# A change to a kernel

A Trainium2 kernel in raw Bass. Each change is traced through the code before it is run; then its result is given, and at the end why.

## The inputs

The reference program's inputs, by name, type and shape:

~~~text
x: float32 [4, 512, 128]
ctx_1024: float32 [4, 77, 128]
itok_BxS_0_1023: int32 [4, 512]
itok_BxS2_0_2047: int32 [4, 77]
mask_Bx1xSxS2_if1: int32 [4, 1, 512, 77]
L0_xattn_W_out: float32 [128, 128]
L0_xattn_b_out: float32 [128]
L0_ffn_W1: float32 [8, 128, 512]
L0_ffn_b1: float32 [8, 512]
L0_ffn_W2: float32 [8, 512, 128]
L0_ffn_b2: float32 [8, 128]
L0_ffn_Wr: float32 [128, 8]
L0_ffn_br: float32 [8]
L1_xattn_W_q: float32 [128, 128]
L1_xattn_b_q: float32 [128]
L1_xattn_W_k: float32 [128, 128]
L1_xattn_b_k: float32 [128]
L1_xattn_W_v: float32 [128, 128]
L1_xattn_b_v: float32 [128]
L1_ffn_router_w: float32 [128, 8]
L1_ffn_router_b: float32 [8]
L1_ffn_sw1: float32 [128, 256]
L1_ffn_sb1: float32 [256]
L1_ffn_sw2: float32 [256, 128]
L1_ffn_sb2: float32 [128]
L1_ffn_rw1: float32 [8, 128, 256]
L1_ffn_rb1: float32 [8, 256]
L1_ffn_rw2: float32 [8, 256, 128]
L1_ffn_rb2: float32 [8, 128]
L2_xattn_q1_w: float32 [128, 128]
L2_xattn_q2_w: float32 [128, 128]
L2_xattn_kv1_w: float32 [256, 128]
L2_xattn_kv2_w: float32 [256, 128]
L2_xattn_proj_w: float32 [128, 128]
L2_xattn_proj_b: float32 [128]
L2_xattn_norm_w: float32 [128]
L2_xattn_lambda_1: float32 [1, 16, 1, 1]
L2_xattn_lambda_2: float32 [1, 16, 1, 1]
L2_ffn_Wg: float32 [128, 8]
L2_ffn_bg: float32 [8]
L2_ffn_W1: float32 [8, 128, 512]
L2_ffn_b1: float32 [8, 512]
L2_ffn_W2: float32 [8, 512, 128]
L2_ffn_b2: float32 [8, 128]
L3_xattn_Wqkv: float32 [384, 128]
L3_xattn_Wout: float32 [128, 128]
L3_xattn_b_out: float32 [128]
L3_xattn_Wgate: float32 [128, 128]
L3_xattn_b_gate: float32 [128]
L3_xattn_gamma: float32 [128]
L3_xattn_beta: float32 [128]
L3_ffn_rms_weight: float32 [128]
L3_ffn_gate_w: float32 [8, 128]
L3_ffn_w1: float32 [8, 448, 128]
L3_ffn_w2: float32 [8, 128, 448]
L3_ffn_w3: float32 [8, 448, 128]
~~~

## The kernel

This version passes the check below. Parts that the changes do not touch are left out, as marked.

~~~python
from contextlib import ExitStack
import numpy as np
import concourse.bass as bass
from concourse import mybir
F32 = mybir.dt.float32
F32R = mybir.dt.float32r
I32 = mybir.dt.int32
U32 = mybir.dt.uint32
ALU = mybir.AluOpType
ACT = mybir.ActivationFunctionType
AX = mybir.AxisListType
P = 128
B, S, K, D = 4, 512, 77, 128
NT = B * S // P
TG = S // P
NG = NT // TG
H, HD = 16, D // 16
RG, HR = 4, 4
E = 8
LN_EPS = 1e-5
# ... lines 21 to 36 stand in the diff
NO_ROW = 2 * B * S + 1
REGION = B * S + SLOTS
EARLY = NT - TG
# ... lines 40 to 46 stand in the diff
    ("L2x_q1", D), ("L2x_q2", D), ("L2x_k1", D), ("L2x_v1", D), ("L2x_k2", D), ("L2x_wo", D),
    ("L2x_bo", D), ("L2x_norm", 1), ("L2x_lam1", H), ("L2x_lam2", H),
# ... lines 49 to 56 left out
for _name, _n in PARAMS:
# ... lines 58 to 61 left out
FFNS = {
# ... lines 63 to 68 left out
def build(nc, x_in, par_in, mask_in, w_in, out, sorted_rows_of, sorted_y):
    ctx = ExitStack()
    def sb(name, shape, dt=F32):
        return ctx.enter_context(nc.sbuf_tensor(name, shape, dt))
    def under(name, widths, skip=()):
        with ExitStack() as freed:
            tensors = []
            for i, n in enumerate(widths):
                if i < len(skip) and skip[i]:
                    freed.enter_context(nc.sbuf_tensor(f"{name}_skip{i}", [P, skip[i]], F32))
                tensors.append(freed.enter_context(nc.sbuf_tensor(f"{name}{i}", [P, n], F32R)))
            return tensors
    def plain_sem(name):
        return ctx.enter_context(nc.semaphore(name))
    roles = {}
    class Signal:
        def __init__(self, role, total):
            sm, base = roles.get(role) or (ctx.enter_context(nc.semaphore(role)), 0)
            self.sem, self.base, self.total = sm, base, total
            roles[role] = (sm, base + total)
        def at(self, n):
            return self.base + n
    def sem(name, total=1):
        return Signal(name, total)
    with ctx:
# ... lines 94 to 104 left out
        hT = sb("hT", [P, 2, 4, 512])
# ... lines 106 to 110 left out
        w_halves = under("w_halves", [4 * 512], skip=[4096 + 4 * H * K])[0]
        halves_3 = under("halves_3", [8 * 4 * 112], skip=[(2 * NT + 16) * ROW + 8 * D])[0]
        halves_2 = under("halves_2", [4 * 512], skip=[4 * PACK["L2f"]])[0]
        regB = sb("regB", [P, 11264])
# ... lines 115 to 123 stand in the diff
        v1 = k3T[0:K, :].rearrange("k (b d) -> k b d", b=B)
        bound = regB[:, 0:NT * K].rearrange("p (t k) -> p t k", t=NT)
        stats = sb("stats", [P, NT, 6])
        mv = sb("mv", [P, NT, 2])
        rstd = sb("rstd", [P, 2, NT])
# ... lines 129 to 137 stand in the diff
        ocT = sb("ocT", [P, 2, P])
        attT = sb("attT", [P, 2, P])
        fin = sb("fin", [P, 5, D])
        gin = sb("gin", [P, 2, D])
# ... lines 142 to 170 left out
        gate = sb("gate", [P, 4, NT])
        ctxn = score[0:K, 0, :, :].rearrange("p h k -> p (h k)")[:, 0:B * D].rearrange("p (b d) -> p b d", b=B)
        PS = ctx.enter_context(nc.psum_tensor("PS", [P, 8, 512], F32))
        def pc(name, rows=P):
            at, n = COLUMN[name]
            return par[0:rows, at:at + n]
        ident = pc("ident")
# ... lines 178 to 182 left out
        emptied = {f: plain_sem(f"{f}_rows_emptied") for f in ("L2f", "L3f")}
        stored = plain_sem("stored")
        v_step = plain_sem("vector_step")
        p_step = plain_sem("pool_step")
        a_step = plain_sem("scalar_step")
# ... lines 188 to 191 left out
            def one(self):
                self.n += 1
                return 1
# ... lines 195 to 213 left out
        def sync_program(sp, last_x_done, x_dones, sparse_sync):
# ... lines 215 to 220 left out
            for f in ("L0f", "L1f"):
                if f == "L1f":
                    sp.wait_ge(const_ready, 1)
                    for s in ("L2f", "L3f"):
                        for e in range(E + 1):
                            r0, r1 = e * REGION, min((e + 1) * REGION, SORTED)
                            sp.dma_start(sorted_rows_of[s][r0:r1, :].rearrange("(n p) c -> p n c", p=P),
                                         empty_row[:, :].unsqueeze(1).to_broadcast([P, (r1 - r0) // P, ROW])).then_inc(emptied[s], 16)
                    sp.wait_ge(x_dones[0].sem, x_dones[0].at(NT))
                w1, w3, w2 = views(f)
                rows = FFNS[f]["rows"]
                for i in range(3):
                    e0, e1 = third(f, i)
                    sp.dma_start(w1[:, e0:e1, :], w_in[f][0][:, e0:e1, :]).then_inc(w_loaded[f][i], 16)
                    sp.dma_start(w2[0:rows, e0:e1, :, :], w_in[f][1][:, e0:e1, :, :]).then_inc(w_loaded[f][i], 16)
# ... lines 236 to 240 left out
            sp.wait_ge(stored, 16 * NG)
        kv_first = {}
# ... lines 243 to 249 stand in the diff
            if tag == "L3x":
                kT_ready = sem("keys_rotated")
# ... lines 252 to 257 left out
            ctxT = k1T[:, :] if tag == "L3x" else pc("ctxT")
            def bank(i):
                return i - 1 if tag == "L0x" else 6 + i % 2
# ... lines 261 to 265 left out
            def tensor_keys(pe):
                if first_k:
                    pe.wait_ge(kv_read.sem, kv_read.at(first_k))
# ... lines 269 to 271 left out
            def tensor_values(pe):
                if n_v >= 2:
                    pe.wait_ge(kv_read.sem, kv_read.at(n_v - 1))
# ... lines 275 to 278 left out
            def tensor_blocks(pe, which):
                pe.wait_ge(kv_read.sem, kv_read.at(n_v + 1))
                for i in which:
# ... lines 282 to 294 stand in the diff
                a.wait_ge(kv_psum.sem, kv_psum.at(1))
                nc.scalar.activation(k1T[:, :], PS[:, bank(0), 0:B * K], ACT.Identity, scale=pc("L3x_gamma"),
                                     bias=pc("L3x_beta")).then_inc(kv_read.sem, 1)
# ... lines 298 to 303 left out
            def vector_ctx(v, st):
                for b in range(B):
                    nc.vector.bn_stats(stats[0:K, b, :], pc("ctx", K)[:, b * D:b * D + D]).then_inc(v_step, st.one())
# ... lines 307 to 312 left out
                for b in range(B):
                    nc.vector.tensor_scalar(ctxn[:, b, :], pc("ctx", K)[:, b * D:b * D + D], mv[0:K, b, 0:1],
                                            rs[0:K, 1, b:b + 1], ALU.subtract, ALU.mult).then_inc(v_step, st.one())
                v.wait_ge(v_step, st.n)
                v.sem_inc(c_ready.sem, 1)
            def vector_keys(v, st):
                for i, w in enumerate(keysW):
# ... lines 320 to 324 left out
                    elif tag == "L2x":
                        nc.vector.tensor_copy((k1T, k2T)[i][:, :], src).then_inc(kv_read.sem, 1)
                    else:
                        nc.vector.tensor_tensor((k2T, k3T)[i][:, 0:B * K].rearrange("p (b k) -> p b k", b=B),
                                                src.rearrange("p (b k) -> p b k", b=B),
                                                pc(("cos", "sin")[i])[:, 0:K].unsqueeze(1).to_broadcast([P, B, K]),
                                                ALU.mult).then_inc(kv_read.sem, 1)
                if tag == "L2x":
                    nc.vector.tensor_tensor(lam[:, :], pc("L2x_lam1"), pc("L2x_lam2"), ALU.subtract).then_inc(v_step, st.one())
                    v.wait_ge(v_step, st.n)
                    nc.vector.tensor_scalar(lam[:, :], lam[:, :], 0.1, None, ALU.add).then_inc(v_step, st.one())
                    v.wait_ge(v_step, st.n)
                if tag == "L3x":
                    v.wait_ge(kv_read.sem, kv_read.at(first_k + 2))
                    nc.vector.tensor_tensor(k2T[:, :], k2T[:, :], k3T[:, 0:B * K], ALU.add).then_inc(kT_ready.sem, 1)
            def vector_values(v, st):
# ... lines 341 to 344 left out
                if tag == "L1x":
                    nc.vector.tensor_tensor(v1[:, :, :], PS[0:K, bank(n_v), :].rearrange("k (b d) -> k b d", b=B),
                                            pc("L1x_bv", K).unsqueeze(1).to_broadcast([K, B, D]), ALU.add)\
                        .then_inc(kv_read.sem, 1)
                    return
                for b in range(B):
                    src = (pc("ctx", K) if tag == "L0x" else PS[0:K, bank(n_v), :])[:, b * D:b * D + D]
                    nc.vector.tensor_copy(vaug[:, b, 0:H, 0:HD], src.rearrange("k (h d) -> k h d", h=H))\
                        .then_inc(v_step, st.one())
                v.wait_ge(v_step, st.n)
# ... lines 355 to 372 stand in the diff
                    parts.setdefault(engine, {})[step] = f
            if tag == "L3x":
# ... lines 375 to 393 left out
            return dict(parts=parts, pool=pool_ctx if tag == "L3x" else None, tensor_start=tensor_start,
                        vector_start=vector_start, keysT=keysT, kT_ready=keys_ready or (kT_ready, 1),
                        all_read=(kv_read, total))
        def norm_stage(tag, x_ready, twice=False, post=None, before=None):
# ... lines 398 to 405 left out
            bank = 6 if before == "ffn" else 0 if tag == "L1f" else 4
            taken = {None: 0, "attention": NG - 1, "ffn": NG}[before]
            def vector_functions(v, st):
# ... lines 409 to 423 left out
                def apply(g):
                    v.wait_ge(rstd_ready.sem, rstd_ready.at(g + 1))
                    for t in range(TG * g, TG * g + TG):
                        dst = qa[:, t * D:t * D + D] if twice else xn[:, t, :]
# ... lines 428 to 500 left out
        def proj_stage(tag, xT_ready, ff):
# ... lines 502 to 508 left out
            def bank(i):
                return {"L1x": 2 + i % 2, "L2x": (0 if i < 4 else 4) + i % 2, "L3x": 4 + i % 2}[tag]
# ... lines 511 to 590 left out
        def attention_stage(tag, q_ready, q_per, kv, after_nm, route=None, plain_ready=None):
            kb = kb_of[tag]
            sets = 2 if tag == "L2x" else 1
            units = NT * sets
# ... lines 595 to 597 left out
            kb_ready = sem("kb_ready", 4 * sets)
            scores_ready = sem("scores", units)
            scores_used = sem("scores_used", units)
            to_shift = sem("to_shift", 0 if sets == 2 else units)
            shifted = sem("shifted_2" if sets == 2 else "shifted", units)
            exp_ready = sem("exp", units)
# ... lines 604 to 609 stand in the diff
            oT_ready = sem("oT", NT)
            y_psum = sem("y_psum", NT)
            x_done = sem("x_done", NT)
            att_ready = sem("attended", NT)
            if tag == "L3x":
                aT_ready = sem("attT", NT)
                g_psum = sem("gate_psum", NT)
                g_in = sem("gate_in", NT)
# ... lines 618 to 620 left out
            if tag == "L2x":
                ss_ready = sem("square_sum", NT)
                rms_ready = sem("rms", NT)
            groups = [range(i, min(i + 4, NBLK)) for i in range(0, NBLK, 4)]
            def tile_of(u):
                return u // sets
            lag = 2 if tag == "L3x" else 3
            uses = []
            for u in range(units + lag):
                g = route["logits_group"](u) if route else None
                if u < units:
                    uses += [("exps", 3 * u), ("exps", 3 * u + 1)]
                if g is not None:
                    uses.append(("rows", g))
                if u < units:
                    uses.append(("exps", 3 * u + 2))
                if g is not None:
# ... lines 638 to 643 stand in the diff
            def wait_for_bank(pe, use):
                i = turn_of[use]
                if i < 2:
# ... lines 647 to 653 stand in the diff
            def after_unit(u):
                d = u - (sets - 1) - lag
                return d // sets if d >= 0 and d % sets == 0 else None
            def tensor(pe):
                def scores(u):
                    t, s = tile_of(u), u % sets
                    b = t // TG
                    pe.wait_ge(q_ready.sem, q_ready.at(max(q_per * (b + 1), 4 if tag == "L2x" else 0)))
                    pe.wait_ge(kb_ready.sem, kb_ready.at(2 * sets if b == 0 else 4 * sets))
# ... lines 663 to 671 left out
                def transposes(u, parts=(0, 1, 2)):
                    pe.wait_ge(exp_ready.sem, exp_ready.at(u + 1))
                    for i in parts:
# ... lines 675 to 707 stand in the diff
                    last = nc.tensor.matmul(PS[:, 7, P:2 * P], ocT[:, t % 2, :], pc(f"{tag}_wo"), start=True, stop=True)
                    if tag == "L3x":
                        last = nc.tensor.matmul(PS[:, 7, 2 * P:3 * P], pc("L3x_wo"), ocT[:, t % 2, :],
                                                start=True, stop=True)
# ... lines 712 to 752 stand in the diff
                    r = route["ranks_part"](u) if route else None
# ... lines 754 to 759 stand in the diff
                def maxima(u, between=None):
                    t = tile_of(u)
                    v.wait_ge(scores_ready.sem, scores_ready.at(u + 1))
                    ps = PS[:, 0:RG, 0:HR * K].rearrange("p r (h k) -> p r h k", h=HR)
                    dst = score[:, u % 3, :, :]
                    dst4 = dst.rearrange("p (r h) k -> p r h k", r=RG)
# ... lines 766 to 771 stand in the diff
                        return
                    if tag == "L0x":
                        other, op = bound[:, t, :], ALU.min
                    else:
                        other, op = pc("tbias")[:, (t % TG) * K:(t % TG) * K + K], ALU.add
                    nc.vector.tensor_tensor(dst4, ps, other.unsqueeze(1).unsqueeze(1).to_broadcast([P, RG, HR, K]), op)\
                        .then_inc(scores_used.sem, 1)
                    if between:
                        between()
                    v.wait_ge(scores_used.sem, scores_used.at(u + 1))
# ... lines 782 to 818 stand in the diff
                    if tag == "L3x":
                        v.wait_ge(aT_ready.sem, aT_ready.at(t + 1))
                    elif t >= 2:
                        v.wait_ge(x_done.sem, x_done.at(t - 1))
                    att = gdiff[:, t % 2, :] if tag == "L3x" else fin[:, 2 + t % 2, :]
                    nc.vector.tensor_tensor(att, PS[:, 7, P:2 * P], pc(f"{tag}_bo"), ALU.add).then_inc(att_ready.sem, 1)
                def add_attended(t):
                    v.wait_ge(att_ready.sem, att_ready.at(t + 1))
# ... lines 827 to 833 stand in the diff
                    v.wait_ge(g_tanh.sem, g_tanh.at(t + 1))
# ... lines 835 to 840 left out
                maxima(0)
                maxima(1)
                for u in range(units + lag + (sets == 1)):
                    done = after_unit(u) if u < units + lag else None
# ... lines 845 to 858 stand in the diff
                            add_attended(done)
                    if route:
# ... lines 861 to 868 stand in the diff
                        route["vector_end"](v, st, u, bank_of)
            def scalar(a, st):
                def exps(u):
# ... lines 872 to 875 left out
                def evacuate_oT(t):
                    a.wait_ge(oT_psum.sem, oT_psum.at(t + 1))
                    nc.scalar.activation(ocT[:, t % 2, :], PS[:, 7, 0:P], ACT.Copy if tag != "L2x" else ACT.Identity,
                                         scale=pc("L2x_norm") if tag == "L2x" else 1.0).then_inc(oT_ready.sem, 1)
# ... lines 880 to 883 left out
                def evacuate_pT(u, i):
                    n, width = 3 * u + i, len(groups[i]) * P
                    bank = bank_of(("exps", n))
# ... lines 887 to 899 stand in the diff
                    if tag == "L3x" and u > lag:
                        t = u - lag - 1
                        a.wait_ge(g_in.sem, g_in.at(t + 1))
                        nc.scalar.activation(gin[:, t % 2, :], gin[:, t % 2, :], ACT.Tanh, scale=0.5).then_inc(g_tanh.sem, 1)
# ... lines 904 to 911 left out
                    if u < units:
                        evacuate_pT(u, 1)
                        g = route["logits_group"](u) if route else None
# ... lines 915 to 920 stand in the diff
                                        pc("heads").unsqueeze(1).unsqueeze(3).to_broadcast([P, b1 - b0, HR, K]), ALU.mult)\
                    .then_inc(kb_ready.sem, 1)
            def less_xn(p, t):
                p.wait_ge(att_ready.sem, att_ready.at(t + 1))
                nc.gpsimd.tensor_tensor(gdiff[:, t % 2, :], gdiff[:, t % 2, :], xn[:, t, :], ALU.subtract).then_inc(diff_ready.sem, 1)
            def pool_key_halves(p, st):
                keys, n_keys = kv["kT_ready"]
                p.wait_ge(keys.sem, keys.at(n_keys))
                for s in range(sets):
                    src, (up, low) = kv["keysT"][s], (key_halves[:, s, i, :] for i in range(2))
                    if tag == "L3x":
                        nc.gpsimd.tensor_scalar(low, src, float(HD) ** -0.5, None, ALU.mult).then_inc(p_step, st.one())
# ... lines 933 to 936 left out
                    nc.gpsimd.tensor_tensor(low, src, up, ALU.subtract).then_inc(p_step, st.one())
# ... lines 938 to 946 left out
            def pool(p, st):
# ... lines 948 to 952 left out
                for t in range(NT):
# ... lines 954 to 956 left out
                    if sets == 1:
                        shift(t)
                        if tag == "L3x" and t >= 4:
                            less_xn(p, t - 4)
                    g, left = divmod(t - 9, TG)
                    if tag == "L0x" and left == 0 and 0 <= g < NG - 2:
                        after_nm["pool_group"](p, g)
                    if tag == "L2x":
                        p.wait_ge(ss_ready.sem, ss_ready.at(t + 1))
# ... lines 966 to 979 left out
        def single_stage(tag, q_ready, kv, after_nm):
# ... lines 981 to 984 left out
            pT_ready = sem("pT", B)
            o_psum = sem("o_psum", B)
# ... lines 987 to 1041 left out
            def scalar(a, st):
                def exps(b):
# ... lines 1044 to 1081 left out
                        nc.tensor.matmul(PS[:, 7, i * P:i * P + P], pc("before"), oh, start=True, stop=True)
# ... lines 1083 to 1244 left out
        def sparse_route(tag, x_ready):
            late = NG - 1
            parts = {"L2f": [(0, 12), (12, 16)], "L3f": [(0, 8), (8, 12), (12, 16)]}[tag]
            rows, sorted_x = sorted_rows[tag], sorted_rows_of[tag]
# ... lines 1249 to 1256 left out
            ranks_psum = sem("ranks", len(parts))
            ranks_read = sem("ranks_read", len(parts))
# ... lines 1259 to 1263 left out
            gap_ready = sem("gate_gap", 1)
            exp_ready = sem("gate_exp", 1)
            gates_ready = sem("gates", 1)
            scattered = sem("rows_scattered", 16 * 2 * NT)
            first_unit = {"L2f": 2 * TG, "L3f": TG}[tag]
            stats_unit = {"L2f": 10, "L3f": 6}[tag]
            def group_at(u, after):
                g, left = divmod(u - stats_unit - after, first_unit)
                return g if left == 0 and 0 <= g < late else None
            def logits_group(u):
                return group_at(u, 1)
# ... lines 1275 to 1296 left out
                nc.tensor.matmul(place, pc("before"), onehots[:, :, t0:t1, :], start=True, stop=False)
# ... lines 1298 to 1302 left out
                    nc.tensor.matmul(within, pc("before"), onehots[:, :, t0:t1, :], start=True, stop=False)
# ... lines 1304 to 1329 left out
                    nc.vector.tensor_scalar(rows[:, 0, t, 0:D], X[:, t, :], mv[:, t, 0:1], rstd[:, 1 if tag == "L3f" else 0, t:t + 1],
                                            ALU.subtract, ALU.mult).then_inc(rows_ready.sem, 1)
# ... lines 1332 to 1430 left out
            def pool_tile(p, st, t):
                g, left = divmod(t - (8 if tag == "L3f" else 3), TG)
# ... lines 1433 to 1456 left out
            def late_vector(v, st):
# ... lines 1458 to 1464 left out
                total = PS[:, 3, 0:2 * E].rearrange("p (a e) -> p a e", a=2)
# ... lines 1466 to 1476 left out
                sums = compared[:, 0:(E + 1) * E].rearrange("p (e k) -> p e k", e=E + 1)
# ... lines 1478 to 1529 left out
            return dict(logits_group=logits_group, ranks_part=ranks_part, rows_read=rows_read, logits_read=logits_read,
                        ranks_read=ranks_read, tensor_rows=tensor_rows, tensor_logits=tensor_logits, tensor_ranks=tensor_ranks,
# ... lines 1532 to 1534 left out
        def sparse_stage(tag, ro, kv=None, after_nm=None, keys=None):
# ... lines 1536 to 1541 left out
            chunks, rows, act, gated = c["chunks"], c["rows"], c["act"], c["gated"]
# ... lines 1543 to 1570 left out
            def second(i):
# ... lines 1572 to 1617 left out
            def tensor(pe):
# ... lines 1619 to 1625 left out
                def hidden(i):
# ... lines 1627 to 1630 left out
                    for k in range(chunks):
# ... lines 1632 to 1634 left out
                        for m in range(mats):
                            w_up, w_low_half = (halves[:, i % 2, m, u, k * rows:(k + 1) * rows] for u in range(2))
                            dst = PS[0:rows, 3 * m + n % 3, 0:SLOTS]
# ... lines 1638 to 1807 left out
        def ffn_stage(tag, nm, ro, kv=None, after_nm=None):
# ... lines 1809 to 1815 left out
            n_e, chunks, rows, gated = c["experts"], c["chunks"], c["rows"], c["gated"]
# ... lines 1817 to 1827 left out
            def tensor(pe):
                if tag == "L0f":
                    pe.wait_ge(par_in_2, 16)
                def hidden(n):
# ... lines 1832 to 1838 left out
                    for k in range(chunks):
# ... lines 1840 to 1842 left out
                        for m in range(2 if gated else 1):
                            w_up, w_low = (halves[:, e % 2, m, u, k * rows:(k + 1) * rows] for u in range(2))
                            dst = PS[0:rows, 2 * m + i % banks, :]
# ... lines 1846 to 1898 left out
            def vector(v, st):
                def gate(n, ks=range(chunks)):
# ... lines 1901 to 1964 left out
                        hidden_read=(h_ready, steps * chunks), sums_read=(y_used, TG * steps))
# ... lines 1966 to 1973 stand in the diff
            v.wait_ge(v_step, st.n)
# ... lines 1975 to 1984 left out
        stages.append(dict(vector=constants_vector, pool=constants_pool))
# ... lines 1986 to 1990 left out
        stages.append(dict(tensor=tensor_start))
        def after(sm, base=0):
# ... lines 1993 to 2001 left out
        for layer in range(4):
# ... lines 2003 to 2013 left out
            else:
# ... lines 2015 to 2027 left out
                if layer >= 2:
                    route_x = {}
                    route = sparse_route(f"L{layer}f", lambda v, t, r=route_x: r["ready"](v, t))
# ... lines 2031 to 2056 left out
        def _(sp):
            sync_program(sp, final, x_dones, sparse_syncs)
        @block.tensor
        def _(pe):
# ... lines 2061 to 2064 left out
        def _(v):
# ... lines 2066 to 2073 left out
        def _(a):
# ... lines 2075 to 2079 left out
        def _(p):
# ... lines 2081 to 2084 left out
def bilinear(n_in, n_out):
# ... lines 2086 to 2088 left out
    at = (np.arange(n_out, dtype=np.float64) + 0.5) * inv - 0.5
    x = np.abs(at[None, :] - np.arange(n_in, dtype=np.float64)[:, None]) / kernel_scale
    w = np.maximum(0.0, 1.0 - x)
    total = w.sum(axis=0, keepdims=True)
# ... lines 2093 to 2095 left out
def tables():
# ... lines 2097 to 2101 left out
    half = HD // 2
    inv = (1.0 / np.float32(10000.0) ** (np.arange(0, HD, 2, dtype=np.float32) / np.float32(HD))).astype(np.float32)
    ang = (np.arange(S, dtype=np.float32)[:, None] * inv[None, :]).astype(np.float32).astype(np.float64)
    d = np.arange(P) % HD
# ... lines 2106 to 2113 stand in the diff
                iota=np.tile(np.arange(E), (P, 1)), thresholds=np.tile(SLOTS * np.arange(E), (P, E)),
                earlier=np.tile((np.arange(E)[None, :] < np.arange(E + 1)[:, None]).reshape(1, -1), (P, 1)),
                tile_number=np.tile(np.arange(TILES), (P, 1)), region_start=np.tile(REGION * np.arange(E), (P, 1)),
# ... lines 2117 to 2119 left out
def kernel(**inp):
# ... lines 2121 to 2129 left out
    ctx = a["ctx_1024"]
# ... lines 2131 to 2134 left out
    p.update(
        ctxT=ctx.transpose(2, 0, 1).reshape(D, B * K), ctx=ctx.transpose(1, 0, 2).reshape(K, B * D),
        L0x_wo=a["L0_xattn_W_out"].T, L0x_bo=row(a["L0_xattn_b_out"]),
# ... lines 2138 to 2152 left out
    for name, (at, n) in COLUMN.items():
        v = np.asarray(p[name], np.float32)
        pack[:v.shape[0], at:at + n] = v
    def first(w):
        return np.ascontiguousarray(w.transpose(1, 0, 2))
    def second(w, n):
# ... lines 2159 to 2162 left out
        at = 0
# ... lines 2164 to 2188 left out
    sorted_rows_of = {f: nc.dram_tensor(f"{f}_sorted_x", (SORTED, ROW), F32).ap() for f in ("L2f", "L3f")}
# ... lines 2190 to 2195 left out
~~~

## The check

Each version is built for the chip and then run in the instruction-level simulator with its race detector on. The run must end, and the outputs must be finite and agree with the reference within bounds. A version can fail by a data race, a semaphore race, a deadlock, NaN or inf, wrong values, a read of memory that it has not written, or a refusal by the build. The simulator fills memory that was never written with NaN and refuses most reads of bytes that still belong to an earlier tile.

## Change 1, to the kernel above

~~~diff
--- before.py
+++ after.py
@@ -21,16 +21,19 @@
 RMS_EPS = 1e-6
 CAPACITY = 615
 NEG = -1.0e20
-NBLK = -(-H * K // P)
-BLOCKS = []
-for _j in range(NBLK):
-    _n = min(P, H * K - _j * P)
-    _h = _j * P // K
-    BLOCKS.append((_h, (_j * P + _n - 1) // K - _h + 1, _n))
+TRIO = 3
+NTRIO = -(-H // TRIO)
+BW = -(-TRIO * K // 2)
+FIRST_HALF = [TRIO * K * g for g in range(NTRIO)]
+SECOND_HALF = [TRIO * K * (g + 1) - BW for g in range(NTRIO - 1)]
+BLOCKS = [(g, FIRST_HALF[g], 0) for g in range(4)] + [(g, SECOND_HALF[g], 1) for g in range(4)]
+BLOCKS += [(4, FIRST_HALF[4], 0), (5, H * K - BW, 0), (4, SECOND_HALF[4], 1)]
+NBLK = len(BLOCKS)
 VW = HD + 1
-NHM = 3 * (NBLK - 1) + BLOCKS[-1][1]
-VB = 12
-VB_COLUMNS = [min(VB, NHM - i) for i in range(0, NHM, VB)]
+TW = TRIO * VW
+HP = NTRIO * TRIO
+VB = 4
+NVB = -(-NBLK // VB)
 SLOTS = 256
 TILES = 2 * B * S // SLOTS + E - 1
 ROW = D + 1
@@ -40,7 +43,7 @@
 SPARE_TILES = TILES - 2 * B * S // SLOTS
 SORTED = E * REGION + SPARE_TILES * SLOTS
 PARAMS = [
-    ("ident", 128), ("heads", HR), ("hmask", NHM), ("wrap", K + P), ("ctxT", B * K), ("ctx", B * D), ("L0x_wo", D), ("L0x_bo", D),
+    ("ident", 128), ("heads", HR), ("hmask", NBLK * TW), ("wrap", K + P), ("ctxT", B * K), ("ctx", B * D), ("L0x_wo", D), ("L0x_bo", D),
     ("iota", E), ("L0f_wr", E), ("L0f_br", E), ("L0f_b1", 32), ("L0f_b2", D),
     ("L1x_wq", D), ("L1x_wk", D), ("L1x_wv", D), ("L1x_bq", 1), ("L1x_bk", 1), ("L1x_bv", D),
     ("L1f_wr", E), ("L1f_br", E), ("L1f_b1", 18), ("L1f_b2", D),
@@ -115,9 +118,9 @@
         kb_of = {tag: kb[:, :].rearrange("p (s n) -> p s n", s=s)[:, :, 0:2 * B * HR * K].rearrange("p s (u b h k) -> p s u b h k", u=2, h=HR, k=K)
                  for tag, s, kb in (("L0x", 1, kb_0), ("L2x", 2, kb_2), ("L3x", 1, kb_3))}
         halves_of = {"L0x": regB[:, NT * K:4096], "L2x": regA[:, 2 * NT * ROW:], "L3x": regB[:, 4 * PACK["L2f"] + 4 * 512:]}
-        vaug = sb("vaug", [K, B, H + 1, VW])
-        vblk = sb("vblk", [P, B, NHM * VW])
-        vfull = sb("vfull", [P, B, H * VW])
+        vaug = sb("vaug", [K, B, HP, VW])
+        vblk = sb("vblk", [P, B, NBLK, 32])
+        sums = sb("sums", [P, 2, P])
         k1T = sb("k1T", [P, B * K])
         k2T = sb("k2T", [P, B * K])
         k3T = sb("k3T", [P, B * D])
@@ -129,9 +132,10 @@
         vare = sb("vare", [P, 2, NT])
         mhalf = sb("mhalf", [P, NT])
         mx = sb("mx", [P, 3, H])
-        rec = sb("rec", [P, 2, H])
+        rec = sb("rec", [P, 2, HP])
         lam = sb("lam", [P, H])
-        oc = sb("oc", [P, 2, D])
+        oc = sb("oc", [P, 2, HP * HD])
+        second = sb("second", [P, HP * HD])
         oc2 = sb("oc2", [P, 2, D])
         oss = sb("oss", [P, 2])
         osr = sb("osr", [P, 2])
@@ -243,7 +247,7 @@
         def kv_stage(tag):
             multi = tag != "L1x"
             first_k, n_v, first_vb = {"L0x": (0, 0, 1), "L1x": (0, 1, 2), "L2x": (0, 2, 3), "L3x": (1, 3, 4)}[tag]
-            total = first_vb + (len(VB_COLUMNS) if multi else 0)
+            total = first_vb + (NVB if multi else 0)
             in_psum = total - (tag == "L0x")
             kv_psum = sem("kv_psum", in_psum)
             kv_read = sem("kv_read", total)
@@ -282,13 +286,12 @@
                     n = first_vb + i
                     if n >= 2 and tag != "L0x":
                         pe.wait_ge(kv_read.sem, kv_read.at(n - 1))
-                    dst = PS[:, bank(n), 0:B * VB * VW].rearrange("p (b c) -> p b c", b=B)
-                    for j in range(4 * i, min(4 * i + 4, NBLK)):
-                        h0, at = BLOCKS[j][0], j * P % K
-                        w = min(3, NHM - 3 * j)
-                        last = nc.tensor.matmul(dst[:, :, 3 * (j % 4) * VW:(3 * (j % 4) + w) * VW],
-                                                pc("wrap", K)[:, at:at + P],
-                                                vaug[:, :, h0:h0 + w, :].rearrange("k b n w -> k b (n w)"),
+                    dst = PS[0:BW, bank(n), 0:B * VB * TW].rearrange("p (b c) -> p b c", b=B)
+                    for j in range(VB * i, min(VB * i + VB, NBLK)):
+                        g, first, _ = BLOCKS[j]
+                        last = nc.tensor.matmul(dst[:, :, j % VB * TW:(j % VB + 1) * TW],
+                                                pc("wrap", K)[:, first % K:first % K + BW],
+                                                vaug[:, :, TRIO * g:TRIO * (g + 1), :].rearrange("k b n w -> k b (n w)"),
                                                 start=True, stop=True)
                     last.then_inc(kv_psum.sem, 1)
             def scalar_ctx(a, st):
@@ -355,18 +358,12 @@
                 v.sem_inc(kv_read.sem, 1)
             def vector_blocks(v, st, which):
                 for i in which:
-                    n, width = first_vb + i, VB_COLUMNS[i]
+                    n, j0, j1 = first_vb + i, VB * i, min(VB * i + VB, NBLK)
                     v.wait_ge(kv_psum.sem, kv_psum.at(in_psum - total + n + 1))
-                    by_block = PS[:, bank(n), 0:B * VB * VW].rearrange("p (b n w) -> p b n w", b=B, w=VW)
-                    ms = pc("hmask")[:, VB * i:VB * i + width].unsqueeze(1).unsqueeze(3)
-                    if i == 0:
-                        nc.vector.tensor_tensor(vfull[:, :, 0:3 * VW].rearrange("p b (n w) -> p b n w", w=VW),
-                                                by_block[:, :, 0:3, :], ms[:, :, 0:3, :].to_broadcast([P, B, 3, VW]),
-                                                ALU.mult).then_inc(v_step, st.one())
-                        v.wait_ge(v_step, st.n)
-                    dst = vblk[:, :, VB * i * VW:(VB * i + width) * VW].rearrange("p b (n w) -> p b n w", w=VW)
-                    nc.vector.tensor_tensor(dst, by_block[:, :, 0:width, :], ms.to_broadcast([P, B, width, VW]), ALU.mult)\
-                        .then_inc(kv_read.sem, 1)
+                    by_block = PS[0:BW, bank(n), 0:B * VB * TW].rearrange("p (b n w) -> p b n w", b=B, w=TW)
+                    ms = pc("hmask", BW)[:, j0 * TW:j1 * TW].rearrange("p (n w) -> p n w", w=TW).unsqueeze(1)
+                    nc.vector.tensor_tensor(vblk[0:BW, :, j0:j1, 0:TW], by_block[:, :, 0:j1 - j0, :],
+                                            ms.to_broadcast([BW, B, j1 - j0, TW]), ALU.mult).then_inc(kv_read.sem, 1)
             parts = {}
             def part(step, **engines):
                 for engine, f in engines.items():
@@ -604,6 +601,8 @@
             pT_psum = sem("pT_psum", 3 * units)
             pT_ready = sem("pT", 3 * units)
             o_psum = sem("o_psum", units)
+            sums_ready = sem("sums", units)
+            o_back = sem("o_back", units)
             o_used = sem("o_used", units)
             o_ready = sem("o", NT)
             oT_psum = sem("oT_psum", NT)
@@ -638,6 +637,8 @@
                     uses.append(("logits", g))
                 if route and route["ranks_part"](u) is not None:
                     uses.append(("ranks", route["ranks_part"](u)))
+                if tag == "L3x" and u >= lag:
+                    uses.append(("gate", u - lag))
             turn_of = {use: i for i, use in enumerate(uses)}
             def bank_of(use):
                 return 4 + turn_of[use] % 2
@@ -647,7 +648,7 @@
                     return
                 kind, n = uses[i - 2]
                 free = {"exps": pT_ready, "rows": route and route["rows_read"], "logits": route and route["logits_read"],
-                        "ranks": route and route["ranks_read"]}[kind]
+                        "ranks": route and route["ranks_read"], "gate": tag == "L3x" and g_in}[kind]
                 pe.wait_ge(free.sem, free.at(n + 1))
             def exps_of(u):
                 return score[:, u % 3, :, :].rearrange("p h k -> p (h k)")
@@ -675,33 +676,31 @@
                         blocks = groups[i]
                         wait_for_bank(pe, ("exps", 3 * u + i))
                         for j in blocks:
-                            w = BLOCKS[j][2]
-                            last = nc.tensor.transpose(PS[0:w, bank_of(("exps", 3 * u + i)), (j % 4) * P:(j % 4) * P + P],
-                                                       exps_of(u)[:, j * P:j * P + w], ident)
+                            first = BLOCKS[j][1]
+                            last = nc.tensor.transpose(PS[0:BW, bank_of(("exps", 3 * u + i)), (j % 4) * P:(j % 4) * P + P],
+                                                       exps_of(u)[:, first:first + BW], ident)
                         last.then_inc(pT_psum.sem, 1)
-                def weighted(u, i):
+                def weighted(u):
                     b = tile_of(u) // TG
-                    if i == 0 and u:
+                    if u:
                         pe.wait_ge(o_used.sem, o_used.at(u))
-                    if i == 0 and tag == "L3x" and u >= 2:
-                        pe.wait_ge(g_in.sem, g_in.at(u - 1))
-                    pe.wait_ge(pT_ready.sem, pT_ready.at(3 * u + i + 1))
-                    for j in groups[i]:
-                        h0, nh, w = BLOCKS[j]
-                        pT = hT[0:w, u % 2, j // 4, (j % 4) * P:(j % 4) * P + P]
-                        if j == 0:
-                            nc.tensor.matmul(PS[:, 6, 0:H * VW], pT, vfull[:, b, :], start=True, stop=False)
-                        else:
-                            last = nc.tensor.matmul(PS[:, 6, h0 * VW:(h0 + nh) * VW], pT,
-                                                    vblk[0:w, b, 3 * j * VW:(3 * j + nh) * VW],
-                                                    start=False, stop=j == NBLK - 1)
-                    if i == len(groups) - 1:
-                        last.then_inc(o_psum.sem, 1)
+                    for j, (g, _, half) in enumerate(BLOCKS):
+                        if j % 4 == 0:
+                            pe.wait_ge(pT_ready.sem, pT_ready.at(3 * u + j // 4 + 1))
+                        slot, c = slice(32 * (g % 4), 32 * (g % 4) + 32), g // 4 * P
+                        last = nc.tensor.matmul(PS[slot, 6, c:c + P], vblk[0:BW, b, j, :],
+                                                hT[0:BW, u % 2, j // 4, (j % 4) * P:(j % 4) * P + P],
+                                                start=half == 0, stop=half == 1 or g == NTRIO - 1)
+                    last.then_inc(o_psum.sem, 1)
+                def sums_back(u):
+                    pe.wait_ge(sums_ready.sem, sums_ready.at(u + 1))
+                    nc.tensor.transpose(PS[:, 6, 0:P], sums[:, 0, :], ident)
+                    nc.tensor.transpose(PS[:, 6, P:P + 64], sums[0:64, 1, :], ident[0:64, 0:64]).then_inc(o_back.sem, 1)
                 def out_transpose(t):
                     pe.wait_ge(o_ready.sem, o_ready.at(t + 1))
                     if t:
                         pe.wait_ge(att_ready.sem, att_ready.at(t))
-                    nc.tensor.transpose(PS[:, 7, 0:P], (oc2 if tag == "L2x" else oc)[:, t % 2, :], ident)\
+                    nc.tensor.transpose(PS[:, 7, 0:P], (oc2 if tag == "L2x" else oc)[:, t % 2, 0:D], ident)\
                         .then_inc(oT_psum.sem, 1)
                 def out_project(t):
                     pe.wait_ge(oT_ready.sem, oT_ready.at(t + 1))
@@ -712,41 +711,35 @@
                     last.then_inc(y_psum.sem, 1)
                 def gate(t):
                     pe.wait_ge(aT_ready.sem, aT_ready.at(t + 1))
-                    if t == NT - 1:
-                        pe.wait_ge(o_used.sem, o_used.at(units))
-                        pe.wait_ge(g_in.sem, g_in.at(t))
-                    nc.tensor.matmul(PS[:, 6, 2 * P:3 * P], attT[:, t % 2, :], pc("L3x_wg"), start=True, stop=True)\
+                    wait_for_bank(pe, ("gate", t))
+                    nc.tensor.matmul(PS[:, bank_of(("gate", t)), 0:P], attT[:, t % 2, :], pc("L3x_wg"), start=True, stop=True)\
                         .then_inc(g_psum.sem, 1)
                 read, n_read = kv["all_read"]
                 pe.wait_ge(read.sem, read.at(n_read))
                 scores(0)
                 scores(1)
+                for _ in range(16):
+                    nc.tensor.matmul(PS[:, 6, P:2 * P], ident, ident, start=True, stop=True)
                 for u in range(units + lag):
                     if u == 0:
                         transposes(0)
                     if u + 2 < units:
                         scores(u + 2)
+                    if 0 < u <= units:
+                        sums_back(u - 1)
                     done = after_unit(u)
                     if done is not None:
                         out_transpose(done)
                     if 0 < u < units:
-                        transposes(u, (0,))
-                    if 0 < u <= units:
-                        weighted(u - 1, 0)
-                    if 0 < u < units:
-                        transposes(u, (1,))
+                        transposes(u, (0, 1))
                     if done is not None:
                         out_project(done)
-                    if 0 < u <= units:
-                        weighted(u - 1, 1)
                     g = route["logits_group"](u) if route else None
                     if g is not None:
                         wait_for_bank(pe, ("rows", g))
                         route["tensor_rows"](pe, g, bank_of(("rows", g)))
                     if 0 < u < units:
                         transposes(u, (2,))
-                    if 0 < u <= units:
-                        weighted(u - 1, 2)
                     if g is not None:
                         wait_for_bank(pe, ("logits", g))
                         route["tensor_logits"](pe, g, bank_of(("logits", g)))
@@ -754,6 +747,8 @@
                     if r is not None:
                         wait_for_bank(pe, ("ranks", r))
                         route["tensor_ranks"](pe, r, bank_of(("ranks", r)))
+                    if u < units:
+                        weighted(u)
                     if done is not None and tag == "L3x":
                         gate(done)
             def vector(v, st):
@@ -766,6 +761,8 @@
                     m = mx[:, u % 3, :]
                     if tag == "L2x":
                         nc.vector.tensor_reduce(m, ps, AX.X, ALU.max).then_inc(v_step, st.one())
+                        if between:
+                            between()
                         v.wait_ge(v_step, st.n)
                         nc.vector.tensor_tensor(dst4, ps, m.rearrange("p (r h) -> p r h", r=RG).unsqueeze(3)
                                                 .to_broadcast([P, RG, HR, K]), ALU.subtract).then_inc(scores_used.sem, 1)
@@ -782,37 +779,38 @@
                     nc.vector.tensor_reduce(m, dst, AX.X, ALU.max).then_inc(to_shift.sem, 1)
                 def normalise(u):
                     t, s = tile_of(u), u % sets
-                    v.wait_ge(o_psum.sem, o_psum.at(u + 1))
-                    if tag == "L3x" and u:
-                        v.wait_ge(g_psum.sem, g_psum.at(u))
-                    o = PS[:, 6, 0:H * VW].rearrange("p (h d) -> p h d", h=H)
+                    v.wait_ge(o_back.sem, o_back.at(u + 1))
+                    o = PS[:, 6, 0:NTRIO * 32].rearrange("p (g c) -> p g c", g=NTRIO)[:, :, 0:TW]
+                    o = o.rearrange("p g (h d) -> p g h d", h=TRIO)
                     r = rec[:, u % 2, :]
-                    nc.vector.reciprocal(r, o[:, :, HD]).then_inc(v_step, st.one())
+                    r3 = r.rearrange("p (g h) -> p g h", g=NTRIO)
+                    nc.vector.reciprocal(r3, o[:, :, :, HD]).then_inc(v_step, st.one())
                     v.wait_ge(v_step, st.n)
                     if tag == "L2x" and s:
-                        nc.vector.tensor_tensor(r, r, lam[:, :], ALU.mult).then_inc(v_step, st.one())
+                        nc.vector.tensor_tensor(r[:, 0:H], r[:, 0:H], lam[:, :], ALU.mult).then_inc(v_step, st.one())
                         v.wait_ge(v_step, st.n)
-                    rb = r.unsqueeze(2).to_broadcast([P, H, HD])
-                    heads = oc[:, t % 2, :].rearrange("p (h d) -> p h d", h=H)
+                    rb = r3.unsqueeze(3).to_broadcast([P, NTRIO, TRIO, HD])
+                    o = o[:, :, :, 0:HD]
+                    def by_head(ap):
+                        return ap.rearrange("p (g h d) -> p g h d", g=NTRIO, h=TRIO)
                     if tag != "L2x":
-                        nc.vector.tensor_tensor(heads, o[:, :, 0:HD], rb, ALU.mult).then_inc(o_used.sem, 1)
+                        nc.vector.tensor_tensor(by_head(oc[:, t % 2, :]), o, rb, ALU.mult).then_inc(o_used.sem, 1)
                         v.wait_ge(o_used.sem, o_used.at(u + 1))
                         v.sem_inc(o_ready.sem, 1)
                         return
                     if s == 0:
-                        nc.vector.tensor_tensor(heads, o[:, :, 0:HD], rb, ALU.mult).then_inc(o_used.sem, 1)
+                        nc.vector.tensor_tensor(by_head(oc[:, t % 2, :]), o, rb, ALU.mult).then_inc(o_used.sem, 1)
                         return
-                    second = fin[:, 0, :].rearrange("p (h d) -> p h d", h=H)
-                    nc.vector.tensor_tensor(second, o[:, :, 0:HD], rb, ALU.mult).then_inc(o_used.sem, 1)
+                    nc.vector.tensor_tensor(by_head(second[:, :]), o, rb, ALU.mult).then_inc(o_used.sem, 1)
                     v.wait_ge(o_used.sem, o_used.at(u + 1))
-                    nc.vector.tensor_tensor(oc[:, t % 2, :], oc[:, t % 2, :], fin[:, 0, :], ALU.subtract)\
-                        .then_inc(v_step, st.one())
-                    v.wait_ge(v_step, st.n)
-                    nc.vector.scalar_tensor_tensor(fin[:, 1, :], oc[:, t % 2, :], 1.0, oc[:, t % 2, :], ALU.mult,
+                    o = oc[:, t % 2, 0:D]
+                    nc.vector.tensor_tensor(o, o, second[:, 0:D], ALU.subtract).then_inc(v_step, st.one())
+                    v.wait_ge(v_step, st.n)
+                    nc.vector.scalar_tensor_tensor(fin[:, 1, :], o, 1.0, o, ALU.mult,
                                                    ALU.mult, accum_out=oss[:, t % 2:t % 2 + 1]).then_inc(ss_ready.sem, 1)
                 def root_mean_square(t):
                     v.wait_ge(rms_ready.sem, rms_ready.at(t + 1))
-                    nc.vector.tensor_scalar(oc2[:, t % 2, :], oc[:, t % 2, :], osr[:, t % 2:t % 2 + 1], None, ALU.mult)\
+                    nc.vector.tensor_scalar(oc2[:, t % 2, :], oc[:, t % 2, 0:D], osr[:, t % 2:t % 2 + 1], None, ALU.mult)\
                         .then_inc(o_ready.sem, 1)
                 def finish(t):
                     v.wait_ge(y_psum.sem, y_psum.at(t + 1))
@@ -827,7 +825,7 @@
                     nc.vector.tensor_tensor(X[:, t, :], X[:, t, :], fin[:, 2 + t % 2, :], ALU.add).then_inc(x_done.sem, 1)
                 def gate_in(t):
                     v.wait_ge(g_psum.sem, g_psum.at(t + 1))
-                    nc.vector.tensor_tensor(gin[:, t % 2, :], PS[:, 6, 2 * P:3 * P], pc("L3x_bg"), ALU.add)\
+                    nc.vector.tensor_tensor(gin[:, t % 2, :], PS[:, bank_of(("gate", t)), 0:P], pc("L3x_bg"), ALU.add)\
                         .then_inc(g_in.sem, 1)
                 def gate_out(t):
                     g, d = gin[:, t % 2, :], gdiff[:, t % 2, :]
@@ -845,14 +843,15 @@
                     if tag == "L2x" and done is not None:
                         root_mean_square(done)
                     before_last = u - lag - 1
-                    add_to_x = None
-                    if sets == 1 and before_last >= 0:
-                        def add_to_x(t=before_last):
-                            (gate_out if tag == "L3x" else add_attended)(t)
+                    def between():
+                        if 0 < u <= units:
+                            normalise(u - 1)
+                        if sets == 1 and before_last >= 0:
+                            (gate_out if tag == "L3x" else add_attended)(before_last)
                     if u + 2 < units:
-                        maxima(u + 2, add_to_x)
-                    elif add_to_x:
-                        add_to_x()
+                        maxima(u + 2, between)
+                    else:
+                        between()
                     if done is not None:
                         finish(done)
                         if tag == "L2x":
@@ -861,8 +860,6 @@
                         route["vector_middle"](v, st, u)
                     elif before_last >= 0:
                         after_nm["vector_tile"](v, st, before_last)
-                    if 0 < u <= units:
-                        normalise(u - 1)
                     if tag == "L3x" and done is not None:
                         gate_in(done)
                     if route:
@@ -887,13 +884,11 @@
                     a.wait_ge(pT_psum.sem, pT_psum.at(n + 1))
                     if i == 0 and u >= 2:
                         a.wait_ge(o_psum.sem, o_psum.at(u - 1))
-                    full = width if groups[i][-1] < NBLK - 1 else width - P
-                    nc.scalar.activation(hT[:, u % 2, i, 0:full], PS[:, bank, 0:full], ACT.Copy)\
-                        .then_inc(*((pT_ready.sem, 1) if full == width else (a_step, st.one())))
-                    if full < width:
-                        rows = BLOCKS[-1][2]
-                        nc.scalar.activation(hT[0:rows, u % 2, i, full:width], PS[0:rows, bank, full:width],
-                                             ACT.Copy).then_inc(pT_ready.sem, 1)
+                    nc.scalar.activation(hT[0:BW, u % 2, i, 0:width], PS[0:BW, bank, 0:width], ACT.Copy).then_inc(pT_ready.sem, 1)
+                def evacuate_sums(u):
+                    a.wait_ge(o_psum.sem, o_psum.at(u + 1))
+                    nc.scalar.activation(sums[:, :, :], PS[:, 6, 0:2 * P].rearrange("p (r q) -> p r q", r=2), ACT.Copy)\
+                        .then_inc(sums_ready.sem, 1)
                 exps(0)
                 for u in range(units + lag + (tag == "L3x")):
                     done = after_unit(u) if u < units + lag else None
@@ -915,6 +910,7 @@
                         if g is not None:
                             route["scalar_rows"](a, g, bank_of(("rows", g)))
                         evacuate_pT(u, 2)
+                        evacuate_sums(u)
             def spread_keys(p, b0, b1, s, i):
                 keysT = key_halves[:, s, i, b0 * K:b1 * K].rearrange("p (b k) -> p b k", k=K).unsqueeze(2).to_broadcast([P, b1 - b0, HR, K])
                 nc.gpsimd.tensor_tensor(kb[:, s, i, b0:b1, :, :], keysT,
@@ -1966,8 +1962,8 @@
         stages = []
         def constants_vector(v, st):
             nc.vector.memset(vaug[:, :, :, HD:VW], 1.0).then_inc(v_step, st.one())
-            nc.vector.memset(vaug[:, :, H:H + 1, 0:HD], 0.0).then_inc(v_step, st.one())
-            nc.vector.memset(vfull[:, :, 3 * VW:], 0.0).then_inc(v_step, st.one())
+            nc.vector.memset(vaug[:, :, H:HP, 0:HD], 0.0).then_inc(v_step, st.one())
+            nc.vector.memset(vblk[:, :, :, TW:32], 0.0).then_inc(v_step, st.one())
             nc.vector.memset(mhalf[:, :], -0.5).then_inc(v_step, st.one())
             nc.vector.memset(empty_row[:, 0:D], 0.0).then_inc(v_step, st.one())
             nc.vector.memset(empty_row[:, D:D + 1].bitcast(U32), NO_ROW).then_inc(v_step, st.one())
@@ -2106,8 +2102,16 @@
     cos = np.cos(ang)[:, d % half].T
     sin = np.sin(ang)[:, d % half].T * np.where(d < half, -1.0, 1.0)[:, None]
     heads = np.arange(P)[:, None] // HD == np.arange(H)[None, :]
-    hmask = np.concatenate([(np.arange(P)[:, None] + j * P) // K == h0 + np.arange(min(3, NHM - 3 * j))[None, :]
-                            for j, (h0, _, _) in enumerate(BLOCKS)], axis=1)
+    def mask_of(j):
+        g, first, half = BLOCKS[j]
+        own = first + np.arange(BW)
+        own = np.where(own // (TRIO * K) == g, own, -1)
+        if half:
+            own = np.where(own >= FIRST_HALF[g] + BW, own, -1)
+        head = own[:, None] // K
+        return np.concatenate([head == (h if h < H else H - 1) for h in range(TRIO * g, TRIO * (g + 1)) for _ in range(VW)], axis=1)
+    hmask = np.zeros((P, NBLK * TW), bool)
+    hmask[0:BW] = np.concatenate([mask_of(j) for j in range(NBLK)], axis=1)
     wrap = np.arange(K + P)[None, :] % K == np.arange(K)[:, None]
     before = np.arange(P)[:, None] < np.arange(P)[None, :]
     return dict(ident=np.eye(P), heads=heads.reshape(P, RG, HR).sum(axis=1), headsc=heads * float(HD) ** -0.5, hmask=hmask, wrap=wrap, before=before, ones=np.ones((P, P)), cos=cos, sin=sin, tbias=tb,
~~~

### Trace

1. Hunks in order.
- Constants: TRIO=3, NTRIO=6, BW=116, 11 BLOCKS, TW=27, HP=18, VB=4, NVB=3.
- `hmask` grows from 29 to 297 columns.
- `vaug`, `vblk`, `rec` and `oc` are reshaped; `sums` and `second` are new; `vfull` is gone.
- kv_stage: block matmuls and masks use 116 rows.
- New semaphores `sums_ready` and `o_back`; the gate becomes a user of banks 4/5.
- Tensor: transposes take 116 columns, `weighted` is turned round, `sums_back` is added, 16 identity matmuls go to bank 6, and the loop order changes.
- Vector: `normalise` reads transposed sums and moves into `between`.
- Scalar: one `evacuate_pT` copy and a new `evacuate_sums`.
- Memsets and the host mask follow the new shapes.

2. Do the blocks cover every column once? FIRST_HALF is 0, 231, ..., 1155 and SECOND_HALF is 115, 346, 577, 808, 1039. Trio 0 owns 0..115 in its first half; its second half starts at 115, and `own >= FIRST_HALF[g] + BW` drops column 115. Trio 5 uses 1116..1231, and `own // (TRIO * K) == g` keeps 1155 upward. `wrap` offsets are at most 38, and 38+116=154 is within 205. Heads 16 and 17 have zero values and a ones column masked like head 15, so their reciprocals are finite. The cover is exact.

3. kv shapes: `B * VB * TW` is 4*4*27=432, inside one 512-column bank. There are three block groups, as before (29 columns in twelves). `vblk` columns 27..31 are zeroed by `memset(vblk[:, :, :, TW:32], 0.0)`, so the 32-column stationary operand contains no unwritten bytes.

4. SBUF growth in floats: hmask +268, vaug +36, vblk +364, vfull −576, sums +256, rec +4, oc +32, second +144. That is +528, or 2112 bytes per partition. The total stands in left-out lines and cannot be formed.

5. Does accumulation in bank 6 survive its start flags? Trios 0..3 go to quadrants 0..3, columns 0..127: starts at j=0..3, then adds at j=4..7. Then j=8 starts trio 4 in quadrant 0, columns 128..255, clearing only bits of the finished trio 0. j=9 starts in quadrant 1, and j=10 adds in quadrant 0, where the bits set by j=8 remain. The Trainium skill's PSUM page limits a clear to the written quadrants of the bank and leaves the data. All row spans start at partition 0, so the tiles differ by column only, which that page permits in one bank.

6. `evacuate_sums` reads all 128 partitions of columns 0..255. Quadrants 2 and 3 of columns 128..255 are not written by `weighted`, but the identity matmuls into `PS[:, 6, P:2 * P]` write them first. `sums_back` puts trio g at columns 32g, and `normalise` takes `(g c)` with c=32, so the layout agrees. Reuse of `sums`: `evacuate_sums(u)` waits `o_psum` of `weighted(u)`, which follows `sums_back(u-1)` on the PE, where matmuls complete in order. Reuse of bank 6: `weighted` waits `o_used.at(u)`.

7. The identity matmuls now reach bank 6 before the first exps. For kv readers, `pe.wait_ge(read.sem, read.at(n_read))` precedes them. Other earlier users of bank 6 lie in left-out lines.

8. The gate in banks 4/5: `uses` appends `("gate", u - lag)` after ranks, and the PE issues it last in iteration u, so the turns match. Next, `exps 3(u+1)+1` waits `g_in.at(u-1)`, which comes from vector iteration u through `gate_in(done)`. That needs only PE work already issued. Where logits and ranks fell in one u, the gate would wait for the logits read; `ranks_part` is left out.

9. Does the scalar/vector/PE ring deadlock? Iteration u: PE `sums_back(u-1)` needs `evacuate_sums(u-1)`, which needs `weighted(u-1)`. Vector `normalise(u-1)` gives `o_used(u)`, then PE `weighted(u)` runs. `maxima(u+2)` needs `scores(u+2)`, which the PE issues before `sums_back`. The ring advances.

10. The moved `normalise`: which waits did its old place give it? Formerly it ran after `finish(done)`, whose `v.wait_ge(y_psum.sem, y_psum.at(t + 1))` proves that `out_project(done)`, hence the earlier `out_transpose(done)`, had completed. Now `normalise(u - 1)` runs in `between`, before `finish(done)`. Does anything replace that wait for `oc`?

11. Take L0x: sets=1, lag=3, so `done` = u-3. At u=3 the PE issues `scores(5)`, `sums_back(2)`, then `out_transpose(0)`, which reads `oc[:, 0, 0:D]`. Vector at u=3 runs `maxima(5, between)`, waiting `scores_ready.at(6)`; then `normalise(2)` waits `o_back.at(3)` and writes `oc[:, 2 % 2, :]`, the same slot 0. Both semaphores are raised by PE instructions ahead of `out_transpose(0)`. The intervening v_step wait is the vector's own. `y_psum.at(1)`, which would prove the read, is waited only later in `finish(0)`.

12. Middle trip u=9: the PE reads `oc[6 % 2]` in `out_transpose(6)` after `sums_back(8)`; vector `normalise(8)` writes `oc[8 % 2]`. Slot 0 again, unordered. Last trip u=16: `out_transpose(13)` against `normalise(15)`, both slot 1. The PE's `o_ready` and `att_ready.at(t)` waits order older vector work before the read, not the read before the new write. In time the read is probably first, as its waits are already met and the vector does a reciprocal first, so values may well be right.

13. The other layers: L3x has lag 2, so `out_transpose(u-3)` was issued in PE iteration u-1, before `sums_back(u-1)`, and `o_back` covers it. L2x transposes `oc2`, and `finish` of the previous tile precedes its rewriting. In L2x, `between` after `tensor_reduce(m)` is followed by `v.wait_ge(v_step, st.n)`, which covers the reduce.

14. Weighing: masks, accumulation, layout and ring hold. The unordered pair on `oc` in L0x recurs from u=3 to u=16 and rests wholly on printed lines; the memory total and earlier bank 6 readers are only open. The forecast is a data race between PE `out_transpose(u-3)` and vector `normalise(u-1)`.

Verdict before the run: it fails with a data race (chance of passing: 14 in 100).

### Result

The version failed with a data race.

~~~text
RaceCondition: Single-core race (core 0)
WRITE(oc) without proper synchronization with prior op READ(oc) which is PE instruction #188, but this WRITE is only synchronized with PE instructions through #187.
Prior Instruction I-1812 :  PE Matmult wait:S[o]>=1 out=[dt.float32@PS_set+3584:[[4096, 128], [1, 128]]] in=[dt.float32@par_set:[[6482, 128], [1, 128]], dt.float32@oc_set:[[288, 128], [1, 128]]] start_tensor_calc=True stop_tensor_calc=True is_transpose=True tile_size=(128, 128) tile_position=(0, 0)  update:S[oT_psum]++1
Current Instruction I-9288 : DVE TensorTensor wait:S[vector_step]>=51 out=[dt.float32@oc_set:[[288, 128], [1, 144]]] in=[dt.float32@PS_set+3072:[[4096, 128], [32, 6], [9, 3], [1, 8]], dt.float32@rec_set:[[36, 128], [1, 18], [0, 8]]] op=AluOpType.mult  update:S[o_used]++1
~~~

## Trying a fix

Step 11 found it: PE #188 is `out_transpose(0)`, reading `oc` slot 0 and raising `oT_psum`; I-9288, which raises `o_used`, is `normalise(2)` overwriting that slot. The repair waits for `oT_psum.at(t - 1)`, the exact read, immediately before the write.

~~~diff
--- before.py
+++ after.py
@@ -795,4 +795,6 @@
                         return ap.rearrange("p (g h d) -> p g h d", g=NTRIO, h=TRIO)
                     if tag != "L2x":
+                        if t >= 2:
+                            v.wait_ge(oT_psum.sem, oT_psum.at(t - 1))
                         nc.vector.tensor_tensor(by_head(oc[:, t % 2, :]), o, rb, ALU.mult).then_inc(o_used.sem, 1)
                         v.wait_ge(o_used.sem, o_used.at(u + 1))
~~~

Tile t-2's transpose now precedes the write of tile t. In L0x it needs only `att_ready.at(t - 2)`, raised one vector iteration earlier, so no ring closes; in L3x it was already ordered. The later increments follow the counted ones on the PE. No memory is added. The main risk is a hidden fault, such as an earlier reader of bank 6 in left-out lines. Chance of passing: 74 in 100.

The patched version passed the check.

The run confirms that `oT_psum.at(t - 1)` closes the reported race and that no second fault shows; the patched version was not run on a chip. The patch cures the fault and gives up overlap of that write with the transpose. By the printed lines, issuing `out_transpose` before `sums_back` would order the read too; that was not run. The forecast's "needs only `att_ready.at(t - 2)`" is false: `pe.wait_ge(o_ready.sem, o_ready.at(t + 1))` also applies, and tile 0 has no `att_ready` wait.

## Why change 1 failed

A write must be ordered after another engine's earlier read of the same bytes; a wait does this when its signal comes from the read itself or from something ordered after it. The Trainium skill's architecture overview calls unsynchronized access by parallel engines a real hazard. Before the change `finish(done)` waited `y_psum`, and `normalise` waited `o_psum`, raised after `out_transpose(done)` on the PE.

On a chip. The same order is missing. Whether bytes would be corrupted is not run; the transpose is issued early and the reciprocal delays the write.

The trace in hindsight. The forecast was right, and steps 10 to 12 decided it. Step 10 credits only the `finish(done)` wait; the old `o_psum` wait protected the slot as well, because the old PE loop issued `out_transpose` before the last `weighted` part. Steps 4, 7 and 8 left doubts on left-out lines: the memory total, earlier bank 6 readers, and `ranks_part`. The patched version has the same allocations, bank 6 use and gate turns, so the build and simulator accept them. Step 12's remark that the read is probably first is a guess on timing, not run.

To carry over. When a signal moves ahead of a reader on its engine's queue, or a writer moves ahead of a wait, recheck every slot that is reused: here, with a lag of 3 and two slots, the tile being read and the tile being written share a slot.
